# Routing ranks computed in three token groups, two of them inside the attention pipeline, with one-hot work moved to GpSimd

A Trainium2 kernel in raw Bass, reviewed for correctness before it was run.

## The reference

~~~python
import numpy as np
import jax
import jax.numpy as jnp
def _softmax(x, axis=-1):
    return jax.nn.softmax(x, axis=axis)
def _gelu(x):
    return jax.nn.gelu(x, approximate=True)
def _silu(x):
    return jax.nn.silu(x)
def _sigmoid(x):
    return jax.nn.sigmoid(x)
def _layernorm(x, axis=-1, eps=1e-05):
    m = jnp.mean(x, axis=axis, keepdims=True)
    v = jnp.var(x, axis=axis, keepdims=True)
    return (x - m) / jnp.sqrt(v + eps)
def _scatter_add(tgt, idx, src, axis=0):
    return tgt.at[idx].add(src)
def _segment_sum(src, seg, n):
    return jax.ops.segment_sum(src, seg, n)
kernel_name = 'mk_adaln_ffn_d1_seqx_r8_f92179'
def setup_inputs(seed: int=0):
    np.random.seed(seed)
    _w = jnp.asarray
    def _rec_inputs():
        import jax
        import jax.numpy as jnp
        _rk = jax.random.key(seed)
        x = 7.22e-05 + 1 * jax.random.normal(jax.random.fold_in(_rk, 1), (16, 128, 256), jnp.float32)
        _lenS = 128 - jax.random.randint(jax.random.fold_in(_rk, 7), (16,), 0, max(1, 128 // 4) + 1, jnp.int32)
        _lenS2 = 128 - jax.random.randint(jax.random.fold_in(_rk, 8), (16,), 0, max(1, 128 // 4) + 1, jnp.int32)
        cond_2048 = jax.random.bernoulli(jax.random.fold_in(_rk, 11), 0.5063, (16, 256)).astype(jnp.float32)
        return (x, cond_2048)
    x, cond_2048 = _rec_inputs()
    def _L0_cond_setup():
        import jax, jax.numpy as jnp
        import numpy as np
        NH = 8
        NEG = -1e+30
        key = jax.random.key(seed)
        k1, k2, k3, k4 = jax.random.split(key, 4)
        B, D, T = (4, 128, 256)
        x = jax.random.normal(k1, (B, D, T), dtype=jnp.float32)
        mask = jax.random.randint(k2, (B, T), 0, 2).astype(jnp.float32)
        lim = float(np.sqrt(6.0 / (D + D)))
        Wq = jax.random.uniform(k3, (D, D), dtype=jnp.float32, minval=-lim, maxval=lim)
        Wo = jax.random.uniform(k4, (D, D), dtype=jnp.float32, minval=-lim, maxval=lim)
        return {'x': x, 'mask': mask, 'Wq': Wq, 'Wo': Wo}
    _L0_cond_all = _L0_cond_setup()
    _L0_cond_in = {k: v for k, v in _L0_cond_all.items() if k in ('Wq', 'Wo')}
    del _L0_cond_all
    def _L0_ffn_setup():
        import jax, jax.numpy as jnp
        import numpy as np
        B, S, H, I, E = (2, 256, 256, 176, 8)
        TOP_K = 2
        key = jax.random.key(seed)
        k0, k1, k2, k3, k4 = jax.random.split(key, 5)
        scale = float(np.sqrt(2.0 / (H + I)))
        return {'hidden_states': jax.random.normal(k0, (B, S, H), dtype=jnp.float32), 'router_w': jax.random.normal(k1, (E, H), dtype=jnp.float32) * H ** (-0.5), 'gate_w': jax.random.normal(k2, (E, I, H), dtype=jnp.float32) * scale, 'up_w': jax.random.normal(k3, (E, I, H), dtype=jnp.float32) * scale, 'down_w': jax.random.normal(k4, (E, H, I), dtype=jnp.float32) * scale}
    _L0_ffn_all = _L0_ffn_setup()
    _L0_ffn_in = {k: v for k, v in _L0_ffn_all.items() if k in ('router_w', 'gate_w', 'up_w', 'down_w')}
    del _L0_ffn_all
    return {'x': x, 'cond_2048': cond_2048, 'L0_cond_Wq': _L0_cond_in['Wq'], 'L0_cond_Wo': _L0_cond_in['Wo'], 'L0_ffn_router_w': _L0_ffn_in['router_w'], 'L0_ffn_gate_w': _L0_ffn_in['gate_w'], 'L0_ffn_up_w': _L0_ffn_in['up_w'], 'L0_ffn_down_w': _L0_ffn_in['down_w']}
def reference(x, cond_2048, L0_cond_Wq, L0_cond_Wo, L0_ffn_router_w, L0_ffn_gate_w, L0_ffn_up_w, L0_ffn_down_w):
    import jax
    import jax.numpy as jnp
    def _L0_cond_ref(x, mask, Wq, Wo):
        import jax, jax.numpy as jnp
        import numpy as np
        NH = 8
        NEG = -1e+30
        B, D, T = x.shape
        dk = D // NH
        scale = 1.0 / jnp.sqrt(jnp.asarray(dk, x.dtype))
        xt = jnp.transpose(x, (0, 2, 1))
        q = xt @ Wq.T
        qh = q.reshape(B, T, NH, dk).transpose(0, 2, 1, 3)
        scores = scale * jnp.einsum('bhqd,bhkd->bhqk', qh, qh)
        cmask = mask[:, None, None, :]
        rmask = mask[:, None, :, None]
        logits = (scores * cmask + (1.0 - cmask) * NEG) * rmask
        attn = jax.nn.softmax(logits, axis=-1)
        ctx = jnp.einsum('bhqk,bhkd->bhqd', attn, qh)
        ctx = ctx.transpose(0, 2, 1, 3).reshape(B, T, D)
        out = ctx @ Wo.T
        return jnp.transpose(out, (0, 2, 1))
    def _L0_ffn_ref(hidden_states, router_w, gate_w, up_w, down_w):
        import jax, jax.numpy as jnp
        import numpy as np
        B, S, H, I, E = (2, 256, 256, 176, 8)
        TOP_K = 2
        b, s, h = hidden_states.shape
        e = router_w.shape[0]
        x = hidden_states.reshape(-1, h)
        logits = jnp.einsum('th,eh->te', x, router_w)
        top_vals, top_idx = jax.lax.top_k(logits, TOP_K)
        top_w = jax.nn.softmax(top_vals, axis=-1)
        expert = top_idx[:, 0]
        weight = top_w[:, 0]
        gate = jnp.einsum('th,eih->eti', x, gate_w)
        up = jnp.einsum('th,eih->eti', x, up_w)
        act = jax.nn.silu(gate) * up
        out_e = jnp.einsum('eti,ehi->eth', act, down_w)
        combine = jax.nn.one_hot(expert, e, dtype=x.dtype) * weight[:, None]
        out = jnp.einsum('eth,te->th', out_e, combine)
        return out.reshape(b, s, h)
    x = x + _L0_ffn_ref(_L0_cond_ref(x, cond_2048, L0_cond_Wq, L0_cond_Wo), L0_ffn_router_w, L0_ffn_gate_w, L0_ffn_up_w, L0_ffn_down_w)
    return x
_drawn_inputs = setup_inputs
def setup_inputs(seed=0):
    import zlib
    import numpy as np
    out = dict(_drawn_inputs(seed))
    spreads = {}
    factors = {}
    for name, (base, spread) in spreads.items():
        noise = np.random.default_rng([zlib.crc32(name.encode()), seed]).standard_normal(out[name].shape)
        drawn = base * np.exp(spread * noise) if base else spread * noise
        out[name] = jnp.asarray(drawn.astype(out[name].dtype))
    for name, factor in factors.items():
        out[name] = (out[name] * factor).astype(out[name].dtype)
    return out
~~~

## The kernel before

This version passed the check below.

Parts that the change does not touch are left out, as marked.

~~~python
from contextlib import ExitStack
import numpy as np
import concourse.bass as bass
from concourse import mybir
F32 = mybir.dt.float32
BF16 = mybir.dt.bfloat16
I32 = mybir.dt.int32
U32 = mybir.dt.uint32
ALU = mybir.AluOpType
ACT = mybir.ActivationFunctionType
AX = mybir.AxisListType
P = 128
NEG = -1e30
NH = 8
DK = P // NH
SRING = 6
LEFT = (0, 1, 2, 0, 0, 1)
RIGHT = (0, 1, 0, 1, 2, 0)
ROWS = 6 * DK
ROW_MASK = ROWS
ROW_MAX = ROW_MASK + 1
ROWS2 = ROW_MAX + 2
NSTACK = 5
NPARTS = 4
NV = 3
NX = 6
NCOND = 4
def adaln_ffn(nc, x, cond, wqT, wvT, woT, routerT, guT, dnT, out):
    B, D, T = x.shape
    E = routerT.shape[1]
    I2 = guT.shape[2]
    I = I2 // 2
    IR = I - P
    NT = T // P
    VC = 2 * DK
    HG = P // VC
    NG = NH // HG
    TOK = B * D
    NS = TOK // P + E - 1
    HL = T + E
    LG = P
    GATE = HL
    XROW = HL + 1
    ROW = XROW + T
    CX = P + E
    HOT = 11
    assert D == P and NT == 2 and B == 16
    ctx = ExitStack()
    with ctx:
        def sb(name, shape, dt=F32):
            return ctx.enter_context(nc.sbuf_tensor(name, shape, dt))
        def sem(name):
            return ctx.enter_context(nc.semaphore(name))
        def sems(name, n):
            return [sem(f"{name}{i}") for i in range(n)]
        bank = [ctx.enter_context(nc.psum_tensor(f"bank{i}", [P, 512], F32)) for i in range(8)]
        Q, VM, POST, PV = 5, 6, 7, 4
        rows_dram = nc.dram_tensor("rows_dram", [TOK, ROW], F32, kind="Internal").ap()
        ident = sb("ident", [P, P])
        ident_b = sb("ident_b", [P, P], BF16)
        turn_rt = sb("turn_rt", [P, NT, CX])
        before = sb("before", [P, P], BF16)
        ones_b = sb("ones_b", [P, P], BF16)
        iota_col = sb("iota_col", [P, P], BF16)
        iota_e = sb("iota_e", [P, E], U32)
        iota_p = sb("iota_p", [P, B, NS], BF16)
        iota_b = sb("iota_b", [P, B, NS], BF16)
        iota_s = sb("iota_s", [P, B, NS], BF16)
        fill = sb("fill", [P, E, B])
# ... lines 70 to 99 left out
        gap_1 = sb("gap_1", [P, B])
        onehot = sb("onehot", [P, B, E], BF16)
        earlier = sb("earlier", [P, B + 1, E], BF16)
        filled = sb("filled", [P, E, B])
        tiles = sb("tiles", [P, E])
# ... lines 105 to 108 left out
        first_tile = sb("first_tile", [P, B])
        rank_of = sb("rank_of", [P, B, E])
        rank = sb("rank", [P, B])
        rank_i = sb("rank_i", [P, B], I32)
        hi_i = sb("hi_i", [P, B], I32)
        lo_i = sb("lo_i", [P, B], I32)
        rank_hi = sb("rank_hi", [P, B])
        hi = sb("hi", [P, B])
        lo = sb("lo", [P, B])
        lo_hot = sb("lo_hot", [P, B, P], BF16)
        hi_hot = sb("hi_hot", [P, B, NS], BF16)
        cols = sb("cols", [P, B, 2, NS], BF16)
        table = sb("table", [P, NS])
        token = sb("token", [P, NS])
# ... lines 123 to 133 left out
        y_sb = [sb(f"y_sb{r}", [P, T]) for r in range(SRING)]
        consts_made = sem("consts_made")
        iotas_made = sem("iotas_made")
        rows_made = sem("rows_made")
# ... lines 138 to 148 left out
        x_out = sem("x_out")
        q_done = sem("q_done")
        q_copied = sem("q_copied")
        qm_made = sem("qm_made")
        part0_made = sem("part0_made")
# ... lines 154 to 174 left out
        pvT_done = sem("pvT_done")
        recip_done = sem("recip_done")
        norm_done = sem("norm_done")
        cx_done = sem("cx_done")
        cx_copied = sem("cx_copied")
        h_done = sem("h_done")
        h_copied = sem("h_copied")
        h_out = sems("h_out", 3)
        top_made = sem("top_made")
        gap_made = sem("gap_made")
        best_made = sem("best_made")
        onehot_made = sem("onehot_made")
        gap_exp = sem("gap_exp")
        gap_added = sem("gap_added")
        gate_made = sem("gate_made")
        added = sem("added")
        route_step = sem("route_step")
        ranks_done = sem("ranks_done")
        cols_made = sem("cols_made")
        lo_made = sem("lo_made")
        lo_hot_made = sem("lo_hot_made")
        rest_hot_made = sem("rest_hot_made")
        table_done = sem("table_done")
        take_made = sem("take_made")
        put_made = sem("put_made")
        experts_found = sem("experts_found")
        got_in = sems("got_in", SRING)
        g_turned = sem("g_turned")
        g_copied = sem("g_copied")
        gu_done = sem("gu_done")
        silu_done = sem("silu_done")
        act_done = sem("act_done")
        a_turned = sem("a_turned")
        a_copied = sem("a_copied")
        dn_done = sem("dn_done")
        y_done = sem("y_done")
        y_out = sems("y_out", SRING)
        N_EXPERT_DMAS = 14
        STEPS = B + 4
        def there(b):
            return 0 <= b < B
        block = ctx.enter_context(nc.Block())
        @block.gpsimd
        def _(pool):
            g = nc.gpsimd
            g.memset(ident[:, :], 0.0).then_inc(consts_made, 1)
            pool.wait_ge(consts_made, 1)
            g.affine_select(out=ident[:, :], in_=ident[:, :], compare_op=ALU.not_equal, fill=1.0, base=0,
                            pattern=[[-1, P]], channel_multiplier=1).then_inc(consts_made, 1)
            g.memset(v_sb[:, :, :, :, :], 0.0).then_inc(values_made, 1)
            pool.wait_ge(values_made, 1)
            g.memset(v_sb[:, :, :, :, DK:DK + 1], 1.0).then_inc(values_made, 1)
            pool.wait_ge(consts_made, 2)
            g.tensor_copy(ident_b[:, :], ident[:, :]).then_inc(consts_made, 1)
            g.tensor_copy(turn_rt[:, 0, 0:P], ident[:, :]).then_inc(turn_made, 1)
            g.tensor_copy(turn_rt[:, 1, E:CX], ident[:, :]).then_inc(turn_made, 1)
            def make_parts(b):
                k, r = b % 2, b % NPARTS
                pool.wait_ge(q_copied, b)
                pool.wait_ge(cond_all_in[b % NCOND], 16 * (b // NCOND + 1))
                if b == 2:
                    pool.wait_ge(first_parts, 2)
                g.tensor_tensor(qm[:, k, :], q_sb[:, k, :], cond_all[:, b % NCOND, :], ALU.mult).then_inc(qm_made, 1)
                pool.wait_ge(qm_made, b)
                if b >= NPARTS:
                    old = b - NPARTS
                    pool.wait_ge(stack_in[old % NSTACK], 16 * 12 * (old // NSTACK + 1))
                g.tensor_copy(parts[:, r, 0, :], qm[:, k, :]).then_inc(part0_made, 1)
                pool.wait_ge(part0_made, b)
                g.tensor_tensor(rest[:, k, :], qm[:, k, :], parts[:, r, 0, :], ALU.subtract).then_inc(rest_made, 1)
                g.tensor_tensor(parts[:, r, 1, :], qm[:, k, :], parts[:, r, 0, :], ALU.subtract).then_inc(parts_made, 1)
                pool.wait_ge(rest_made, b)
                pool.wait_ge(parts_made, 2 * b - 1)
                g.tensor_tensor(parts[:, r, 2, :], rest[:, k, :], parts[:, r, 1, :], ALU.subtract).then_inc(parts_made, 1)
            def split_max(b):
                k = b % 2
                pool.wait_ge(max_done, NH * (b + 1))
                if b >= 2:
                    pool.wait_ge(max_turned, b - 1)
                g.tensor_copy(max_parts[:, k, :, 0, :], row_max[:, k, :, :]).then_inc(max_hi_made, 1)
                pool.wait_ge(max_hi_made, b + 1)
                g.tensor_tensor(max_parts[:, k, :, 1, :], row_max[:, k, :, :], max_parts[:, k, :, 0, :],
                                ALU.subtract).then_inc(max_lo_made, 1)
            def add_tokens(b):
                pool.wait_ge(onehot_made, b + 1)
                if b > 0:
                    pool.wait_ge(added, b)
                g.tensor_tensor(earlier[:, b + 1, :], earlier[:, b, :], onehot[:, b, :], ALU.add).then_inc(added, 1)
            def add_gap(b):
                pool.wait_ge(gap_exp, b + 1)
                g.tensor_scalar(gap_1[:, b:b + 1], gap_e[:, b:b + 1], 1.0, None, ALU.add).then_inc(gap_added, 1)
            def iota(ap, pattern, base=0, per_partition=0):
                g.iota(ap, pattern, base=base, channel_multiplier=per_partition,
                       allow_small_or_imprecise_dtypes=True).then_inc(iotas_made, 1)
            make_parts(1)
            make_parts(2)
            g.memset(one_e[:, :], 1.0).then_inc(iotas_made, 1)
            g.memset(earlier[:, 0, :], 0.0).then_inc(iotas_made, 1)
            iota(iota_e[:, :], [[1, E]])
            for s in range(STEPS):
                if there(s - 1):
                    split_max(s - 1)
                if there(s + 3):
                    make_parts(s + 3)
                if there(s - 4):
                    add_tokens(s - 4)
                    add_gap(s - 4)
                if s == 1:
                    g.memset(before[:, :], 1.0).then_inc(consts_made, 1)
                    g.memset(ones_b[:, :], 1.0).then_inc(consts_made, 1)
                    pool.wait_ge(consts_made, 5)
                    g.affine_select(out=before[:, :], in_=before[:, :], compare_op=ALU.is_gt, fill=0.0, base=0,
                                    pattern=[[1, P]], channel_multiplier=-1).then_inc(consts_made, 1)
                    iota(iota_col[:, :], [[1, P]])
                if s == 2:
                    iota(iota_p[:, :, :], [[0, B], [0, NS]], 0, 1)
                if s == 3:
                    iota(iota_b[:, :, :], [[1, B], [0, NS]], 1)
                if s == 4:
                    iota(iota_s[:, :, :], [[0, B], [1, NS]])
                if s == 5:
                    iota(fill[:, :, :], [[0, E], [P, B]])
                    iota(tile_e[:, :, :], [[1, NS], [0, E]])
                    pool.wait_ge(iotas_made, 9)
            pool.wait_ge(lo_made, 1)
            for b in range(HOT, B):
                g.tensor_scalar(lo_hot[:, b, :], iota_col[:, :], lo[:, b:b + 1], None, ALU.is_equal).then_inc(rest_hot_made, 1)
            for k in range(3):
                pool.wait_ge(h_out[k], 16 * len(range(k, B, 3)))
            pool.wait_ge(x_out, 16 * B)
            pool.wait_ge(take_made, 1)
            out_rows = out.rearrange("b d t -> (b d) t")
            for n in range(NS + SRING):
                c, m = n % SRING, n - SRING
                if m >= 0:
                    pool.wait_ge(y_done, m + 1)
                    if m == 0:
                        pool.wait_ge(put_made, 1)
                    g.indirect_dma_start(out_rows, bass.IndirectOffsetOnAxis(ap=put_i[:, m:m + 1], axis=0),
                                         y_sb[c][:, :], None, bounds_check=TOK - 1,
                                         oob_is_err=False).then_inc(y_out[c], 16)
                if n < NS:
                    g.indirect_dma_start(got[c][:, :], None, rows_dram[:, :],
                                         bass.IndirectOffsetOnAxis(ap=take_i[:, n:n + 1], axis=0)).then_inc(got_in[c], 16)
            for c in range(SRING):
                pool.wait_ge(y_out[c], 16 * len(range(c, NS, SRING)))
        def load_x(eng, b):
            if b >= NX:
                eng.wait_ge(v_done, b - NX + 1)
            eng.dma_start(x_sb[:, b % NX, :], x[b]).then_inc(x_in[b % NX], 16)
        def load_cond(eng, b):
            if b == NCOND:
                eng.wait_ge(first_masked, 1)
            elif b > NCOND:
                eng.wait_ge(qm_made, b - NCOND)
            eng.dma_start(cond_all[:, b % NCOND, :], cond[b:b + 1, :].to_broadcast([P, T])).then_inc(cond_all_in[b % NCOND], 16)
        def stack_part(eng, b, side, slot):
            part = (LEFT, RIGHT)[side][slot]
# ... lines 333 to 406 left out
        def _(pe):
            t_ = nc.tensor
            def project_q(b):
                pe.wait_ge(x_in[b % NX], 16 * (b // NX + 1))
# ... lines 411 to 414 left out
                else:
                    pe.wait_ge(q_copied, b - 1)
                t_.matmul(bank[Q][:, 0:T], wq_sb[:, :], x_sb[:, b % NX, :], start=True, stop=True).then_inc(q_done, 1)
            def project_v(b):
                if b == 0:
# ... lines 420 to 422 left out
                for k in range(NT):
                    mm = t_.matmul(bank[VM][:, T + k * P:T + (k + 1) * P], x_sb[:, b % NX, k * P:(k + 1) * P], wv_sb[:, :],
                                   start=True, stop=True)
                mm.then_inc(v_done, 1)
            def turn_max(b):
                pe.wait_ge(max_lo_made, b + 1)
                pe.wait_ge(v_copied, b + 1)
                if b == 0:
                    pe.wait_ge(consts_made, 3)
                to = bank[VM][:, :].bitcast(BF16)
                for q in range(NT):
                    mm = t_.transpose(to[0:2 * NH, q * P:(q + 1) * P],
                                      max_parts[:, b % 2, q, :, :].rearrange("p a h -> p (a h)"), ident_b[:, :])
                mm.then_inc(max_turned, 1)
            def scores_for_max(b, h):
# ... lines 438 to 442 left out
                for q in range(NT):
                    mm = t_.matmul(bank[h % 2][:, q * T:(q + 1) * T], stack[k][0:ROWS, 0, h, q * P:(q + 1) * P],
                                   stack[k][0:ROWS, 1, h, :], start=True, stop=True)
                mm.then_inc(s1_done, 1)
            def scores_for_exp(b, h):
# ... lines 448 to 453 left out
                for q in range(NT):
                    mm = t_.matmul(bank[2 + h % 2][:, q * T:(q + 1) * T], stack[k][0:ROWS2, 0, h, q * P:(q + 1) * P],
                                   stack[k][0:ROWS2, 1, h, :], start=True, stop=True)
                mm.then_inc(s2_done, 1)
            def apply_probs(b, g, k):
# ... lines 459 to 464 left out
                for c in range(HG):
                    mm = t_.matmul(bank[PV][c * VC:(c + 1) * VC, g * T:(g + 1) * T], v_sb[:, b % NV, k, HG * g + c, :],
                                   probs[:, HG * g + c, k, :], start=(k == 0), stop=(k == NT - 1))
                if k == NT - 1:
                    mm.then_inc(pv_done, 1)
            def turn_products(b):
# ... lines 471 to 473 left out
                for q in range(NT):
                    for g in range(NG):
                        mm = t_.transpose(bank[POST][:, (q * NG + g) * P:(q * NG + g + 1) * P],
                                          pv_sb[:, g, q * P:(q + 1) * P], ident[:, :])
                mm.then_inc(pvT_done, 1)
            def turn_context(b):
                pe.wait_ge(norm_done, b + 1)
                if b == 0:
                    pe.wait_ge(router_in, 32)
                    pe.wait_ge(turn_made, 2)
                for k in range(NT):
                    mm = t_.matmul(bank[POST][:, k * P:k * P + CX], ctx_sb[:, k, :], turn_rt[:, k, :],
                                   start=(k == 0), stop=(k == NT - 1), skip_group_check=True)
                mm.then_inc(cx_done, 1)
            def project_out(b):
                pe.wait_ge(cx_copied, b + 1)
                if b == 0:
                    pe.wait_ge(wo_in, 16)
                t_.matmul(bank[POST][:, 0:HL], wo_sb[:, :], cx_sb[:, :], start=True, stop=True).then_inc(h_done, 1)
            project_q(0)
            project_q(1)
            project_q(2)
            for s in range(STEPS):
                for h in range(NH):
                    if there(s):
                        scores_for_max(s, h)
                    if there(s - 2):
                        scores_for_exp(s - 2, h)
                    if h in (0, 1) and there(s - 3):
                        apply_probs(s - 3, 1, h)
                    if h == 2:
                        if there(s - 1):
                            turn_max(s - 1)
                        if there(s + 3):
                            project_q(s + 3)
                    if h == 3 and there(s - 3):
                        turn_products(s - 3)
                    if h == 4 and there(s):
                        project_v(s)
                    if h in (5, 6) and there(s - 2):
                        apply_probs(s - 2, 0, h - 5)
                    if h == 5 and there(s - 3):
                        turn_context(s - 3)
                    if h == 7 and there(s - 3):
                        project_out(s - 3)
            pe.wait_ge(added, B)
            pe.wait_ge(consts_made, 6)
            t_.matmul(bank[0][:, 0:B * E], before[:, :], onehot[:, :, :].rearrange("p b e -> p (b e)"), start=True, stop=False)
            t_.matmul(bank[0][:, 0:B * E], ones_b[:, :], earlier[:, 0:B, :].rearrange("p b e -> p (b e)"), start=False, stop=True)
            t_.matmul(bank[1][:, 0:E], ones_b[:, :], earlier[:, B, :], start=True, stop=True).then_inc(ranks_done, 1)
            pe.wait_ge(cols_made, 1)
            order = list(range(HOT, B)) + list(range(HOT))
            pe.wait_ge(rest_hot_made, B - HOT)
            for b in order:
                if b < HOT:
                    pe.wait_ge(lo_hot_made, b + 1)
                mm = t_.matmul(bank[2][:, 0:2 * NS], lo_hot[:, b, :], cols[:, b, :, :].rearrange("p a s -> p (a s)"),
                               start=(b == order[0]), stop=(b == order[-1]))
            mm.then_inc(table_done, 1)
            pe.wait_ge(experts_found, 1)
            pe.wait_ge(experts_in, 16 * N_EXPERT_DMAS)
            def expert_of(n):
                return pe.value_load(expert_i[0:1, n:n + 1], min_val=0, max_val=E - 1)
            def turn_got(n):
                c = n % SRING
                pe.wait_ge(got_in[c], 16 * (n // SRING + 1))
                if n > 0:
                    pe.wait_ge(g_copied, n)
                for k in range(NT):
                    at = k * (P + E)
                    mm = t_.transpose(bank[0][:, k * P:(k + 1) * P], got[c][:, at:at + P], ident[:, :])
                mm.then_inc(g_turned, 1)
            def gate_up(n, e):
                m2 = n % 2
                pe.wait_ge(g_copied, n + 1)
                if n >= 2:
                    pe.wait_ge(act_done, n - 1)
                for k in range(NT):
                    mm = t_.matmul(bank[1 + m2][:, 0:I2], gotT[:, m2, k, :],
                                   gu_sb[:, k, bass.ds(e, 1), :].rearrange("p a i -> p (a i)"),
                                   start=(k == 0), stop=(k == NT - 1))
                mm.then_inc(gu_done, 1)
            def turn_act(n):
                m2 = n % 2
                pe.wait_ge(act_done, n + 1)
                if n > 0:
                    pe.wait_ge(a_copied, n)
                t_.transpose(bank[3][:, 0:P], act_sb[:, m2, 0:P], ident[:, :])
                t_.transpose(bank[3][0:IR, P:2 * P], act_sb[:, m2, P:I], ident[:, :]).then_inc(a_turned, 1)
            def down(n, e):
                m2 = n % 2
                pe.wait_ge(a_copied, n + 1)
                if n >= 2:
                    pe.wait_ge(y_done, n - 1)
                t_.matmul(bank[4 + m2][:, 0:T], actT[:, m2, 0, :],
                          dn_sb[:, bass.ds(e, 1), :].rearrange("p a t -> p (a t)"), start=True, stop=False)
                t_.matmul(bank[4 + m2][:, 0:T], actT[0:IR, m2, 1, :],
                          dn2_sb[:, bass.ds(e, 1), :].rearrange("p a t -> p (a t)"),
                          start=False, stop=True).then_inc(dn_done, 1)
            for n in range(NS + 3):
                if n >= 1 and n - 1 < NS:
                    e_up = expert_of(n - 1)
                if n >= 3:
                    e_down = expert_of(n - 3)
                if n < NS:
                    turn_got(n)
                if n >= 1 and n - 1 < NS:
                    gate_up(n - 1, e_up)
                if n >= 2 and n - 2 < NS:
                    turn_act(n - 2)
                if n >= 3:
                    down(n - 3, e_down)
        @block.scalar
        def _(act):
            a = nc.scalar
            def copy_q(b):
                act.wait_ge(q_done, b + 1)
                if b >= 3:
                    act.wait_ge(qm_made, b - 2)
                a.copy(q_sb[:, b % 2, :], bank[Q][:, 0:T]).then_inc(q_copied, 1)
            def copy_v(b):
                act.wait_ge(v_done, b + 1)
# ... lines 596 to 601 left out
            def exponential(b, h):
                act.wait_ge(s2_done, NH * b + h + 1)
                if h % HG == 0 and b > 0:
                    act.wait_ge(pv_done, NG * (b - 1) + h // HG + 1)
                a.activation(probs[:, h, :, :].rearrange("p k t -> p (k t)"), bank[2 + h % 2][:, 0:NT * T], ACT.Exp,
# ... lines 607 to 642 left out
            for s in range(STEPS):
                for h in range(NH):
# ... lines 645 to 654 left out
                    if h == 2 and there(s + 3):
                        copy_q(s + 3)
                    if h == 3 and there(s - 1):
                        write_max(s - 1)
                    if h == 4 and there(s - 4):
                        exp_gap(s - 4)
                    if h == 5 and there(s):
                        copy_v(s)
                    if h == 6 and there(s - 3):
                        copy_context(s - 3)
            act.wait_ge(gap_exp, B)
# ... lines 666 to 686 left out
        def _(dve):
# ... lines 688 to 691 left out
            minus_rows(0)
            dve.wait_ge(q_done, 1)
            dve.wait_ge(cond_all_in[0], 16)
            v.tensor_tensor(qm[:, 0, :], bank[Q][:, 0:T], cond_all[:, 0, :], ALU.mult).then_inc(first_masked, 1)
            dve.wait_ge(first_masked, 1)
            v.tensor_copy(parts[:, 0, 0, :], qm[:, 0, :]).then_inc(first_hi, 1)
            dve.wait_ge(first_hi, 1)
            v.tensor_tensor(rest[:, 0, :], qm[:, 0, :], parts[:, 0, 0, :], ALU.subtract).then_inc(first_rest, 1)
            v.tensor_tensor(parts[:, 0, 1, :], qm[:, 0, :], parts[:, 0, 0, :], ALU.subtract).then_inc(first_parts, 1)
            dve.wait_ge(first_rest, 1)
            dve.wait_ge(first_parts, 1)
            v.tensor_tensor(parts[:, 0, 2, :], rest[:, 0, :], parts[:, 0, 1, :], ALU.subtract).then_inc(first_parts, 1)
            for k in range(1, NSTACK):
                minus_rows(k)
            dve.wait_ge(cond_in, 16)
            all_heads = cond_sb[:, :].rearrange("b (o t) -> b o t", o=1).to_broadcast([B, NH, T])
            v.tensor_scalar(mask2[:, 0, :, :], all_heads, -NEG, NEG, ALU.mult, ALU.add).then_inc(mask_made, 1)
            v.tensor_copy(mask2[:, 1, :, :], all_heads).then_inc(mask_made, 1)
            def reduce_max(b, h):
                dve.wait_ge(s1_done, NH * b + h + 1)
                if h == 0 and b >= 2:
                    dve.wait_ge(max_lo_made, b - 1)
                v.tensor_reduce(row_max[:, b % 2, :, h:h + 1],
                                bank[h % 2][:, 0:NT * T].rearrange("p (q k) -> p q k", q=NT), AX.X, ALU.max).then_inc(max_done, 1)
            def copy_max(b):
                dve.wait_ge(max_turned, b + 1)
                if b >= 2:
                    dve.wait_ge(max_in[b % 2], 16 * (b // 2))
                v.tensor_copy(max_rows[:, b % 2, :], bank[VM][:, :].bitcast(BF16)[0:2 * NH, 0:T]).then_inc(max_copied, 1)
            def normalize(b):
                dve.wait_ge(pvT_done, b + 1)
                if b > 0:
                    dve.wait_ge(cx_done, b)
                pv = bank[POST][:, :].rearrange("p (g c) -> p g c", c=VC)
                v.reciprocal(rsum[:, :], pv[:, :, DK]).then_inc(recip_done, 1)
                dve.wait_ge(recip_done, b + 1)
                v.tensor_tensor(ctx_sb[:, :, :].rearrange("p k (h c) -> p (k h) c", h=NH), pv[:, :, 0:DK],
                                rsum[:, :].rearrange("p (g o) -> p g o", o=1).to_broadcast([P, NT * NH, DK]),
                                ALU.mult).then_inc(norm_done, 1)
            def logits_of(b):
                return h_sb[:, b % 3, LG:LG + E]
            def find_top(b):
                dve.wait_ge(h_copied, b + 1)
                v.max(out=top[:, b % 2, :], in_=logits_of(b)).then_inc(top_made, 1)
            def find_best(b):
                dve.wait_ge(top_made, b + 1)
                v.tensor_tensor(gap[:, b:b + 1], top[:, b % 2, 1:2], top[:, b % 2, 0:1], ALU.subtract).then_inc(gap_made, 1)
                v.max_index(out=best[:, b % 2, :], in_max=top[:, b % 2, :], in_values=logits_of(b)).then_inc(best_made, 1)
            def mark_best(b):
                dve.wait_ge(best_made, b + 1)
                if b == 0:
                    dve.wait_ge(iotas_made, 3)
                v.tensor_tensor(onehot[:, b, :], iota_e[:, :], best[:, b % 2, 0:1].to_broadcast([P, E]),
                                ALU.is_equal).then_inc(onehot_made, 1)
            def make_gate(b):
                dve.wait_ge(gap_added, b + 1)
                v.reciprocal(h_sb[:, b % 3, GATE:GATE + 1], gap_1[:, b:b + 1]).then_inc(gate_made, 1)
            for s in range(STEPS):
                for h in range(NH):
                    if there(s):
                        reduce_max(s, h)
                    if h == 1 and there(s - 4):
                        find_top(s - 4)
                    if h == 2 and there(s - 1):
                        copy_max(s - 1)
                    if h == 3 and there(s - 4):
                        find_best(s - 4)
                        mark_best(s - 4)
                    if h == 4 and there(s - 3):
                        normalize(s - 3)
                    if h == 6 and there(s - 4):
                        make_gate(s - 4)
            marked = [0]
            def mark(ins):
                marked[0] += 1
                ins.then_inc(route_step, 1)
                return marked[0]
            def need(step):
                dve.wait_ge(route_step, step)
            def per_token(ap, n):
                return ap.rearrange("p (b o) -> p b o", o=1).to_broadcast([P, B, n])
            dve.wait_ge(iotas_made, 9)
            dve.wait_ge(ranks_done, 1)
            is_filled = mark(v.tensor_tensor(filled[:, :, :], bank[1][:, 0:E].rearrange("p (e o) -> p e o", o=1).to_broadcast([P, E, B]),
                                             fill[:, :, :], ALU.is_gt))
            is_rank_of = mark(v.tensor_tensor(rank_of[:, :, :], bank[0][:, 0:B * E].rearrange("p (b e) -> p b e", b=B),
                                              onehot[:, :, :], ALU.mult))
            need(is_filled)
            is_tiles = mark(v.tensor_reduce(tiles[:, :], filled[:, :, :], AX.X, ALU.add))
            need(is_rank_of)
            is_rank = mark(v.tensor_reduce(rank[:, :], rank_of[:, :, :], AX.X, ALU.add))
            need(is_tiles)
            is_tiles_to = mark(v.tensor_tensor_scan(tiles_to[:, :], one_e[:, :], tiles[:, :], 0.0, ALU.mult, ALU.add))
            need(is_rank)
            is_rank_i = mark(v.tensor_copy(rank_i[:, :], rank[:, :]))
            need(is_tiles_to)
            is_start = mark(v.tensor_tensor(start[:, :], tiles_to[:, :], tiles[:, :], ALU.subtract))
            need(is_rank_i)
            is_lo_i = mark(v.tensor_scalar(lo_i[:, :], rank_i[:, :], P - 1, None, ALU.bitwise_and))
            is_hi_i = mark(v.tensor_scalar(hi_i[:, :], rank_i[:, :], 7, None, ALU.logical_shift_right))
            need(is_start)
            is_start_of = mark(v.tensor_tensor(start_of[:, :, :], start[:, :].rearrange("p (o e) -> p o e", o=1).to_broadcast([P, B, E]),
                                               onehot[:, :, :], ALU.mult))
            need(is_lo_i)
            v.tensor_copy(lo[:, :], lo_i[:, :]).then_inc(lo_made, 1)
            need(is_hi_i)
            mark(v.tensor_copy(rank_hi[:, :], hi_i[:, :]))
            need(is_start_of)
            is_first = mark(v.tensor_reduce(first_tile[:, :], start_of[:, :, :], AX.X, ALU.add))
            need(is_first)
            is_hi = mark(v.tensor_tensor(hi[:, :], first_tile[:, :], rank_hi[:, :], ALU.add))
            need(is_hi)
            is_hot = mark(v.tensor_tensor(hi_hot[:, :, :], iota_s[:, :, :], per_token(hi[:, :], NS), ALU.is_equal))
            dve.wait_ge(lo_made, 1)
            for b in range(HOT):
                v.tensor_scalar(lo_hot[:, b, :], iota_col[:, :], lo[:, b:b + 1], None, ALU.is_equal).then_inc(lo_hot_made, 1)
                if b == 0:
                    need(is_hot)
                    v.tensor_tensor(cols[:, :, 0, :], hi_hot[:, :, :], iota_b[:, :, :], ALU.mult)
                    v.tensor_tensor(cols[:, :, 1, :], hi_hot[:, :, :], iota_p[:, :, :], ALU.mult).then_inc(cols_made, 1)
            to_b = tiles_to[0:1, :].rearrange("p (o e) -> p o e", o=1).to_broadcast([1, NS, E])
            is_cmp = mark(v.tensor_tensor(expert_cmp[:, :, :], tile_e[:, :, :], to_b, ALU.is_ge))
            need(is_cmp)
            is_expert = mark(v.tensor_reduce(expert_f[:, :], expert_cmp[:, :, :], AX.X, ALU.add))
            need(is_expert)
            v.tensor_scalar(expert_i[:, :], expert_f[:, :], float(E - 1), None, ALU.min).then_inc(experts_found, 1)
            dve.wait_ge(table_done, 1)
            need(mark(v.tensor_scalar(table[:, :], bank[2][:, 0:NS], float(P), -float(P), ALU.mult, ALU.add)))
            need(mark(v.tensor_tensor(token[:, :], table[:, :], bank[2][:, NS:2 * NS], ALU.add)))
            v.tensor_scalar(take_i[:, :], token[:, :], 0.0, None, ALU.max).then_inc(take_made, 1)
            need(mark(v.tensor_scalar(empty[:, :], token[:, :], 0.0, float(2 * TOK), ALU.is_lt, ALU.mult)))
            v.tensor_tensor(put_i[:, :], token[:, :], empty[:, :], ALU.add).then_inc(put_made, 1)
            for n in range(NS + 3):
                m = n - 1
                if 0 <= m < NS:
                    dve.wait_ge(silu_done, m + 1)
                    if m >= 2:
                        dve.wait_ge(a_turned, m - 1)
                    dve.wait_ge(got_in[m % SRING], 16 * (m // SRING + 1))
                    v.scalar_tensor_tensor(out=act_sb[:, m % 2, :], in0=silu[:, m % 2, :], scalar=got[m % SRING][:, GATE:GATE + 1],
                                           in1=bank[1 + m % 2][:, I:I2], op0=ALU.mult, op1=ALU.mult).then_inc(act_done, 1)
                m = n - 3
                if 0 <= m < NS:
                    c = m % SRING
                    dve.wait_ge(dn_done, m + 1)
                    if m >= SRING:
                        dve.wait_ge(y_out[c], 16 * (m // SRING))
                    v.tensor_tensor(y_sb[c][:, :], bank[4 + m % 2][:, 0:T], got[c][:, XROW:ROW], ALU.add).then_inc(y_done, 1)
def kernel(x, cond_2048, L0_cond_Wq, L0_cond_Wo, L0_ffn_router_w, L0_ffn_gate_w, L0_ffn_up_w, L0_ffn_down_w):
    import numpy as np
# ... lines 842 to 850 left out
    }
    nc = bacc.Bacc("TRN2", target_bir_lowering=False, num_devices=1)
    arrays, args = {}, []
    for name, a in data.items():
        a = np.ascontiguousarray(a)
        arrays[f"in_{name}"] = a
        args.append(nc.dram_tensor(f"in_{name}", a.shape, mb.dt.from_np(a.dtype), kind="ExternalInput").ap())
    args.append(nc.dram_tensor("out_0", x.shape, mb.dt.from_np(x.dtype), kind="ExternalOutput").ap())
    adaln_ffn(nc, *args)
    r = run(nc, [arrays], core_ids=[0])
    return r.results[0]["out_0"]
~~~

## The change

The tail between attention and the expert stage waited for one large rank computation over all 16 batches. This version computes ranks for batches 0–7 at step 12 and for 8–13 at step 18, using the free half of the Q bank, and leaves only 14–15 for the end. GpSimd builds 14 of the 16 `lo_hot` one-hot matrices while the pipeline still runs, and VectorE builds the last two. Expert totals get their own semaphore, `counts_done`.

~~~diff
--- before.py
+++ after.py
@@ -42,9 +42,10 @@
     GATE = HL
     XROW = HL + 1
     ROW = XROW + T
     CX = P + E
-    HOT = 11
+    RANKED = [(0, 8, 12), (8, 14, 18), (14, 16, None)]
+    DVE_HOT = 14
     assert D == P and NT == 2 and B == 16
     ctx = ExitStack()
     with ctx:
         def sb(name, shape, dt=F32):
@@ -189,8 +190,10 @@
         gate_made = sem("gate_made")
         added = sem("added")
         route_step = sem("route_step")
         ranks_done = sem("ranks_done")
+        counts_done = sem("counts_done")
+        rank_hi_made = sem("rank_hi_made")
         cols_made = sem("cols_made")
         lo_made = sem("lo_made")
         lo_hot_made = sem("lo_hot_made")
         rest_hot_made = sem("rest_hot_made")
@@ -265,8 +268,10 @@
                 g.tensor_scalar(gap_1[:, b:b + 1], gap_e[:, b:b + 1], 1.0, None, ALU.add).then_inc(gap_added, 1)
             def iota(ap, pattern, base=0, per_partition=0):
                 g.iota(ap, pattern, base=base, channel_multiplier=per_partition,
                        allow_small_or_imprecise_dtypes=True).then_inc(iotas_made, 1)
+            def mark_lo(b):
+                g.tensor_scalar(lo_hot[:, b, :], iota_col[:, :], lo[:, b:b + 1], None, ALU.is_equal).then_inc(rest_hot_made, 1)
             make_parts(1)
             make_parts(2)
             g.memset(one_e[:, :], 1.0).then_inc(iotas_made, 1)
             g.memset(earlier[:, 0, :], 0.0).then_inc(iotas_made, 1)
@@ -278,8 +283,17 @@
                     make_parts(s + 3)
                 if there(s - 4):
                     add_tokens(s - 4)
                     add_gap(s - 4)
+                if s in (13, 14, 15, 16):
+                    if s == 13:
+                        pool.wait_ge(lo_made, 1)
+                    for b in range(2 * (s - 13), 2 * (s - 12)):
+                        mark_lo(b)
+                if s == 18:
+                    pool.wait_ge(lo_made, 2)
+                    for b in range(8, DVE_HOT):
+                        mark_lo(b)
                 if s == 1:
                     g.memset(before[:, :], 1.0).then_inc(consts_made, 1)
                     g.memset(ones_b[:, :], 1.0).then_inc(consts_made, 1)
                     pool.wait_ge(consts_made, 5)
@@ -295,11 +309,8 @@
                 if s == 5:
                     iota(fill[:, :, :], [[0, E], [P, B]])
                     iota(tile_e[:, :, :], [[1, NS], [0, E]])
                     pool.wait_ge(iotas_made, 9)
-            pool.wait_ge(lo_made, 1)
-            for b in range(HOT, B):
-                g.tensor_scalar(lo_hot[:, b, :], iota_col[:, :], lo[:, b:b + 1], None, ALU.is_equal).then_inc(rest_hot_made, 1)
             for k in range(3):
                 pool.wait_ge(h_out[k], 16 * len(range(k, B, 3)))
             pool.wait_ge(x_out, 16 * B)
             pool.wait_ge(take_made, 1)
@@ -489,8 +500,14 @@
                 pe.wait_ge(cx_copied, b + 1)
                 if b == 0:
                     pe.wait_ge(wo_in, 16)
                 t_.matmul(bank[POST][:, 0:HL], wo_sb[:, :], cx_sb[:, :], start=True, stop=True).then_inc(h_done, 1)
+            def count_earlier(to, a, z):
+                pe.wait_ge(added, z)
+                pe.wait_ge(consts_made, 6)
+                t_.matmul(to, before[:, :], onehot[:, a:z, :].rearrange("p b e -> p (b e)"), start=True, stop=False)
+                t_.matmul(to, ones_b[:, :], earlier[:, a:z, :].rearrange("p b e -> p (b e)"),
+                          start=False, stop=True).then_inc(ranks_done, 1)
             project_q(0)
             project_q(1)
             project_q(2)
             for s in range(STEPS):
@@ -503,8 +520,15 @@
                         apply_probs(s - 3, 1, h)
                     if h == 2:
                         if there(s - 1):
                             turn_max(s - 1)
+                        if s == 12:
+                            pe.wait_ge(q_copied, s + 2)
+                            count_earlier(bank[Q][:, T:T + 8 * E], 0, 8)
+                        if s == 18:
+                            pe.wait_ge(q_copied, B - 1)
+                            pe.wait_ge(lo_made, 1)
+                            count_earlier(bank[Q][:, T:T + 6 * E], 8, 14)
                         if there(s + 3):
                             project_q(s + 3)
                     if h == 3 and there(s - 3):
                         turn_products(s - 3)
@@ -515,21 +539,17 @@
                     if h == 5 and there(s - 3):
                         turn_context(s - 3)
                     if h == 7 and there(s - 3):
                         project_out(s - 3)
-            pe.wait_ge(added, B)
-            pe.wait_ge(consts_made, 6)
-            t_.matmul(bank[0][:, 0:B * E], before[:, :], onehot[:, :, :].rearrange("p b e -> p (b e)"), start=True, stop=False)
-            t_.matmul(bank[0][:, 0:B * E], ones_b[:, :], earlier[:, 0:B, :].rearrange("p b e -> p (b e)"), start=False, stop=True)
-            t_.matmul(bank[1][:, 0:E], ones_b[:, :], earlier[:, B, :], start=True, stop=True).then_inc(ranks_done, 1)
+            count_earlier(bank[0][:, 0:2 * E], 14, B)
+            t_.matmul(bank[1][:, 0:E], ones_b[:, :], earlier[:, B, :], start=True, stop=True).then_inc(counts_done, 1)
+            pe.wait_ge(rest_hot_made, DVE_HOT)
             pe.wait_ge(cols_made, 1)
-            order = list(range(HOT, B)) + list(range(HOT))
-            pe.wait_ge(rest_hot_made, B - HOT)
-            for b in order:
-                if b < HOT:
-                    pe.wait_ge(lo_hot_made, b + 1)
+            for b in range(B):
+                if b >= DVE_HOT:
+                    pe.wait_ge(lo_hot_made, b - DVE_HOT + 1)
                 mm = t_.matmul(bank[2][:, 0:2 * NS], lo_hot[:, b, :], cols[:, b, :, :].rearrange("p a s -> p (a s)"),
-                               start=(b == order[0]), stop=(b == order[-1]))
+                               start=(b == 0), stop=(b == B - 1))
             mm.then_inc(table_done, 1)
             pe.wait_ge(experts_found, 1)
             pe.wait_ge(experts_in, 16 * N_EXPERT_DMAS)
             def expert_of(n):
@@ -745,8 +765,35 @@
                                 ALU.is_equal).then_inc(onehot_made, 1)
             def make_gate(b):
                 dve.wait_ge(gap_added, b + 1)
                 v.reciprocal(h_sb[:, b % 3, GATE:GATE + 1], gap_1[:, b:b + 1]).then_inc(gate_made, 1)
+            marked = [0]
+            def mark(ins):
+                marked[0] += 1
+                ins.then_inc(route_step, 1)
+                return marked[0]
+            def need(step):
+                dve.wait_ge(route_step, step)
+            def per_token(ap, n):
+                return ap.rearrange("p (b o) -> p b o", o=1).to_broadcast([P, B, n])
+            def own_ranks(group, counts):
+                a, z, _ = RANKED[group]
+                if group == 0:
+                    dve.wait_ge(q_done, B)
+                dve.wait_ge(ranks_done, group + 1)
+                need(mark(v.tensor_tensor(rank_of[:, a:z, :], counts.rearrange("p (b e) -> p b e", e=E),
+                                          onehot[:, a:z, :], ALU.mult)))
+                return mark(v.tensor_reduce(rank[:, a:z], rank_of[:, a:z, :], AX.X, ALU.add))
+            def split_ranks(group, is_rank):
+                a, z, _ = RANKED[group]
+                need(is_rank)
+                need(mark(v.tensor_copy(rank_i[:, a:z], rank[:, a:z])))
+                is_lo_i = mark(v.tensor_scalar(lo_i[:, a:z], rank_i[:, a:z], P - 1, None, ALU.bitwise_and))
+                is_hi_i = mark(v.tensor_scalar(hi_i[:, a:z], rank_i[:, a:z], 7, None, ALU.logical_shift_right))
+                need(is_lo_i)
+                v.tensor_copy(lo[:, a:z], lo_i[:, a:z]).then_inc(lo_made, 1)
+                need(is_hi_i)
+                v.tensor_copy(rank_hi[:, a:z], hi_i[:, a:z]).then_inc(rank_hi_made, 1)
             for s in range(STEPS):
                 for h in range(NH):
                     if there(s):
                         reduce_max(s, h)
@@ -760,56 +807,44 @@
                     if h == 4 and there(s - 3):
                         normalize(s - 3)
                     if h == 6 and there(s - 4):
                         make_gate(s - 4)
-            marked = [0]
-            def mark(ins):
-                marked[0] += 1
-                ins.then_inc(route_step, 1)
-                return marked[0]
-            def need(step):
-                dve.wait_ge(route_step, step)
-            def per_token(ap, n):
-                return ap.rearrange("p (b o) -> p b o", o=1).to_broadcast([P, B, n])
+                    if s == 12 and h == 5:
+                        is_rank = own_ranks(0, bank[Q][:, T:T + 8 * E])
+                    if s == 12 and h == 7:
+                        split_ranks(0, is_rank)
+                    if s == 18 and h == 5:
+                        split_ranks(1, own_ranks(1, bank[Q][:, T:T + 6 * E]))
             dve.wait_ge(iotas_made, 9)
-            dve.wait_ge(ranks_done, 1)
+            dve.wait_ge(counts_done, 1)
             is_filled = mark(v.tensor_tensor(filled[:, :, :], bank[1][:, 0:E].rearrange("p (e o) -> p e o", o=1).to_broadcast([P, E, B]),
                                              fill[:, :, :], ALU.is_gt))
-            is_rank_of = mark(v.tensor_tensor(rank_of[:, :, :], bank[0][:, 0:B * E].rearrange("p (b e) -> p b e", b=B),
-                                              onehot[:, :, :], ALU.mult))
+            is_rank = own_ranks(2, bank[0][:, 0:2 * E])
             need(is_filled)
             is_tiles = mark(v.tensor_reduce(tiles[:, :], filled[:, :, :], AX.X, ALU.add))
-            need(is_rank_of)
-            is_rank = mark(v.tensor_reduce(rank[:, :], rank_of[:, :, :], AX.X, ALU.add))
             need(is_tiles)
             is_tiles_to = mark(v.tensor_tensor_scan(tiles_to[:, :], one_e[:, :], tiles[:, :], 0.0, ALU.mult, ALU.add))
-            need(is_rank)
-            is_rank_i = mark(v.tensor_copy(rank_i[:, :], rank[:, :]))
             need(is_tiles_to)
             is_start = mark(v.tensor_tensor(start[:, :], tiles_to[:, :], tiles[:, :], ALU.subtract))
-            need(is_rank_i)
-            is_lo_i = mark(v.tensor_scalar(lo_i[:, :], rank_i[:, :], P - 1, None, ALU.bitwise_and))
-            is_hi_i = mark(v.tensor_scalar(hi_i[:, :], rank_i[:, :], 7, None, ALU.logical_shift_right))
             need(is_start)
             is_start_of = mark(v.tensor_tensor(start_of[:, :, :], start[:, :].rearrange("p (o e) -> p o e", o=1).to_broadcast([P, B, E]),
                                                onehot[:, :, :], ALU.mult))
-            need(is_lo_i)
-            v.tensor_copy(lo[:, :], lo_i[:, :]).then_inc(lo_made, 1)
-            need(is_hi_i)
-            mark(v.tensor_copy(rank_hi[:, :], hi_i[:, :]))
+            split_ranks(2, is_rank)
             need(is_start_of)
             is_first = mark(v.tensor_reduce(first_tile[:, :], start_of[:, :, :], AX.X, ALU.add))
+            dve.wait_ge(rank_hi_made, len(RANKED))
             need(is_first)
             is_hi = mark(v.tensor_tensor(hi[:, :], first_tile[:, :], rank_hi[:, :], ALU.add))
+            dve.wait_ge(lo_made, len(RANKED))
+            v.tensor_scalar(lo_hot[:, DVE_HOT, :], iota_col[:, :], lo[:, DVE_HOT:DVE_HOT + 1], None,
+                            ALU.is_equal).then_inc(lo_hot_made, 1)
             need(is_hi)
             is_hot = mark(v.tensor_tensor(hi_hot[:, :, :], iota_s[:, :, :], per_token(hi[:, :], NS), ALU.is_equal))
-            dve.wait_ge(lo_made, 1)
-            for b in range(HOT):
-                v.tensor_scalar(lo_hot[:, b, :], iota_col[:, :], lo[:, b:b + 1], None, ALU.is_equal).then_inc(lo_hot_made, 1)
-                if b == 0:
-                    need(is_hot)
-                    v.tensor_tensor(cols[:, :, 0, :], hi_hot[:, :, :], iota_b[:, :, :], ALU.mult)
-                    v.tensor_tensor(cols[:, :, 1, :], hi_hot[:, :, :], iota_p[:, :, :], ALU.mult).then_inc(cols_made, 1)
+            v.tensor_scalar(lo_hot[:, DVE_HOT + 1, :], iota_col[:, :], lo[:, DVE_HOT + 1:DVE_HOT + 2], None,
+                            ALU.is_equal).then_inc(lo_hot_made, 1)
+            need(is_hot)
+            v.tensor_tensor(cols[:, :, 0, :], hi_hot[:, :, :], iota_b[:, :, :], ALU.mult)
+            v.tensor_tensor(cols[:, :, 1, :], hi_hot[:, :, :], iota_p[:, :, :], ALU.mult).then_inc(cols_made, 1)
             to_b = tiles_to[0:1, :].rearrange("p (o e) -> p o e", o=1).to_broadcast([1, NS, E])
             is_cmp = mark(v.tensor_tensor(expert_cmp[:, :, :], tile_e[:, :, :], to_b, ALU.is_ge))
             need(is_cmp)
             is_expert = mark(v.tensor_reduce(expert_f[:, :], expert_cmp[:, :, :], AX.X, ALU.add))
~~~

## The check

The check is the build for the chip, then a run in the instruction-level simulator with its race detector on. The run must end, and the outputs must be finite and agree with the reference within bounds. The ways it can end:

A. it passes
B. a data race: two accesses to the same memory (SBUF, PSUM or DRAM) that nothing orders, a PSUM bank conflict among them
C. a semaphore race: a wait that different increments can meet, or an increment or clear that is not ordered with a wait and can change what the wait sees
D. deadlock or hang: instructions wait on each other for ever, whether the build finds the cycle, the simulator stops, or the run times out
E. NaN or inf turns up in an output or on the way
F. wrong values: finite, but they differ from the reference by more than the check allows
G. a read of memory that was never written or still holds another tile's data, or an access out of bounds
H. the build refuses the kernel: no space, an operand or instruction that the hardware rules do not allow, or a check of the builder such as low-precision accumulation
I. the chip stops the program with an error

## The review, before the run

**Bank Q (5), the newly shared bank.** It now holds q in columns 0:256 and counts in 256:320.
- At s=12, `pe.wait_ge(q_copied, s + 2)` waits for 14. `make_parts(1)` waits for `q_copied` 1 and `project_q(b)` for b-1, so `copy_q` starts at b=1 and 14 means `copy_q(14)` has ended. The PE write therefore does not meet the ScalarE read.
- `project_q(15)` then writes columns 0:256 of the same bank with `start=True`. The Trainium skill's PSUM page says this clears written bits and not data, and the count group is already closed. `scores_for_max` already relies on this with two `start=True` halves read together.
- VectorE reads only after `dve.wait_ge(q_done, B)`. There are 16 projections, so the last PE write is complete.
- At s=18, PE rewrites the columns after `q_copied` 15, the maximum reached, and `lo_made` 1. The latter follows the group 0 read of `rank_of` on VectorE.

**Least trusted place.** `own_ranks(0, ...)` and ScalarE's `copy_q(15)` both read bank 5 after `q_done` 16, in disjoint columns. No visible semaphore orders them.
- The same skill page counts read against read on one bank as a collision on silicon.
- No bytes are shared and neither access writes, so an ordinary race rule does not fire.
- An overlap in time is also unlikely. `copy_q(15)` follows `exponential(10,2)` closely. VectorE must first finish `reduce_max(12,5)`, whose scores come after `scores_for_exp(10,4)` and `project_v(12)` on PE. By bank reuse those scores wait for that same exponential. The 512-wide reduction alone outlasts a 256-column copy.
- Waiting for `q_copied` at B-1 would have closed the gap.

**Deadlock, traced by step.**
- PE at s=12 needs `added` 8. GpSimd produces it at s=11 from `mark_best(7)` on VectorE at s=11, h=3. `make_parts(14)` comes before it and needs `copy_q(14)` of s=11. Nothing in that chain needs PE beyond s=12, h=2.
- GpSimd at s=13 waits for `lo_made` 1, which VectorE gives at s=12, h=7.
- PE at s=18 needs `added` 14, from GpSimd at s=17.
- GpSimd at s=18 waits for `lo_made` 2 after `add_gap(14)`, so `make_gate(14)` at h=6 is not starved. VectorE gives `lo_made` 2 at h=5, before `make_gate(14)`.

**Semaphore counts.**
- `rest_hot_made`: 4×2 + 6 = 14, and PE waits for `DVE_HOT` = 14.
- `lo_hot_made`: 2 increments, waits for 1 and 2.
- `lo_made` and `rank_hi_made`: 3 each, final waits 3.
- `ranks_done`: 3, waits 1, 2, 3. `counts_done`: 1.
- `route_step` numbers follow VectorE program order, since every `mark` call is traced where it is issued. Each of these semaphores has one incrementing engine.

**VectorE dependencies on its own results.** `rank_of` → `rank` → `rank_i` → `lo_i`/`hi_i` are each separated by `need`. `lo` and `rank_hi` are waited for by count before `hi` and the last `lo_hot` writes. `hi_hot` waits for `is_hi`, and `cols` waits for `is_hot`.

**Ranges.** `onehot[:, a:z]` and `earlier[:, a:z]` are complete once `added` reaches z. `earlier[:, 0]` is ordered through `iotas_made` 3 and the first `onehot`. The groups cover 0:8, 8:14 and 14:16 without a hole, in disjoint slices of `rank`, `lo` and `rank_hi`. `iota_col` is covered by the GpSimd wait for `iotas_made` 9 at s=5, well before s=13.

**Banks 0, 1 and 2 at the end.** `added` 16 comes after the last `reduce_max` reads of banks 0 and 1. Bank 2 was last read by an exponential that `apply_probs` consumed. VectorE reads banks 0 and 1 only after `counts_done`, when PE has finished both.

**Numerics.** Counts are small integers in bf16 operands with fp32 sums, as before. The summation per batch is unchanged: `before` times `onehot`, plus ones times `earlier`. Table accumulation runs b=0 to 15 with matching start and stop.

**Build.** Two more semaphores, no new tensors, and the same instruction forms on smaller slices.

Chances: A 0.76, B 0.14, C 0.02, D 0.03, E 0.01, F 0.02, G 0.01, H 0.01, I 0.00.

Forecast: A

## The result

The version failed with a data race.

~~~text
PsumBankConflict: PSUM bank conflict (core 0): DVE READ(bank5) and the earlier Activation READ(bank5) both use PSUM bank 5, partitions 0-31, and nothing orders them: the earlier instruction is Activation instruction #224 and engine DVE is only synchronized with Activation instructions through #222. Two engines may not access one 2048-byte PSUM bank within the same 32-partition quadrant at the same time, reads included and whether or not their bytes overlap (here partitions 0-127 on Activation and 0-127 on DVE): the bank is one single-ported RAM per partition and the hardware does not arbitrate. On trn2 the NEFF runs to completion and NRT reports TRAINIUM_NC_ERROR_TYPE_PSUM_COLLISION (NRT_EXEC_COMPLETED_WITH_ERR, code 1004), a colliding read can return corrupted data and a colliding Activation or DVE write is mostly dropped; measured for every pairing of a PE write, an Activation read or write and a DVE read or write in one block, clean across quadrants and across banks. Order the two with a semaphore wait, or put them on different banks. (neuron-cc's scheduler fences such pairs, in a pass concourse does not run; Tile serializes the accesses to each PSUM bank.)
Prior Instruction I-4116 : ACT TensorCopy wait:S[qm_made]>=13 out=[dt.float32@q_sb_set+256:[[512, 128], [1, 256]]] in=[dt.float32@bank5_set:[[512, 128], [1, 256]]]  update:S[q_copied]++1
Current Instruction I-4951 : DVE TensorTensor wait:S[ranks_done]>=1 out=[dt.float32@rank_of_set:[[128, 128], [1, 64]]] in=[dt.float32@bank5_set+256:[[512, 128], [1, 64]], dt.bfloat16@onehot_set:[[128, 128], [1, 64]]] op=AluOpType.mult  update:S[route_step]++1
~~~

## The repair

A later version passed the same check. Against the failing version:

~~~diff
--- before.py
+++ after.py
@@ -772,19 +772,19 @@
                 ins.then_inc(route_step, 1)
                 return marked[0]
             def need(step):
                 dve.wait_ge(route_step, step)
             def per_token(ap, n):
                 return ap.rearrange("p (b o) -> p b o", o=1).to_broadcast([P, B, n])
             def own_ranks(group, counts):
                 a, z, _ = RANKED[group]
                 if group == 0:
-                    dve.wait_ge(q_done, B)
+                    dve.wait_ge(q_copied, B - 1)
                 dve.wait_ge(ranks_done, group + 1)
                 need(mark(v.tensor_tensor(rank_of[:, a:z, :], counts.rearrange("p (b e) -> p b e", e=E),
                                           onehot[:, a:z, :], ALU.mult)))
                 return mark(v.tensor_reduce(rank[:, a:z], rank_of[:, a:z, :], AX.X, ALU.add))
             def split_ranks(group, is_rank):
                 a, z, _ = RANKED[group]
                 need(is_rank)
                 need(mark(v.tensor_copy(rank_i[:, a:z], rank[:, a:z])))
                 is_lo_i = mark(v.tensor_scalar(lo_i[:, a:z], rank_i[:, a:z], P - 1, None, ALU.bitwise_and))
~~~

## Why

**The two accesses.** The tool's prior instruction is the ScalarE copy with `wait:S[qm_made]>=13`, writing `q_sb_set+256`. In `copy_q` the wait is `act.wait_ge(qm_made, b - 2)` and the slot is `b % 2`, so b = 15. It is issued at s = 12, h = 2 by `copy_q(s + 3)`, and it reads `bank[Q][:, 0:T]`.

The current instruction is the VectorE `TensorTensor` with `wait:S[ranks_done]>=1`. It reads 64 columns at `bank5_set+256`, which is `bank[Q][:, T:T + 8 * E]`. That is the multiply in `own_ranks(0, ...)` at s = 12, h = 5. Both accesses cover partitions 0-127 of bank 5.

**Why nothing orders them.** Before this change the visible use of that bank was q alone: PE writes, VectorE reads batch 0 (`first_masked`), a ScalarE copy reads each later batch, and PE waits for the copy. The change puts counts in the free columns and has VectorE read the bank again, with no wait against the last ScalarE copy.

The order of events is:
- On PE at s = 12, `pe.wait_ge(q_copied, s + 2)` waits for 14, the copy of batch 14. Then `count_earlier` writes the counts and `project_q(15)` writes q for batch 15.
- That projection raises `q_done` to 16.
- `copy_q(15)` waits for `q_done` at b + 1 = 16.
- VectorE runs `dve.wait_ge(q_done, B)`, which is also 16, and then waits for `ranks_done` 1. The count group is issued before the projection.

So both readers wait for the same PE increment, and neither waits for the other. The wait on `q_done` orders VectorE after the PE writes and after what PE itself had waited for, `q_copied` 14 included. It says nothing of `copy_q(15)`.

Other chains through PE do give VectorE some ScalarE history. The tool puts that history at #222, while the copy is #224. Which instruction #222 is, the message does not say.

The columns 0:256 and 256:320 do not overlap, and both accesses are reads. That does not help: the message states that two engines may not use one bank in one quadrant at the same time, "reads included and whether or not their bytes overlap".

**The repair.** One line changes: `dve.wait_ge(q_done, B)` becomes `dve.wait_ge(q_copied, B - 1)`.

The visible waits number `q_copied` from batch 1 (`make_parts(1)` waits for 1), so 15 means that `copy_q(15)` has completed. ScalarE alone raises this semaphore in the code printed, and batch 15 is the last.

The old wait is not lost, because `copy_q(15)` itself waited for `q_done` 16. VectorE is therefore after both the last projection and the last copy.

This is a true ordering on completion, so it cures the conflict and does not merely silence the check. The later version passed the same check, which also shows that the new wait is met.

**Group 1** needs no such line. At s = 18 PE waits for `q_copied` 15 before it writes those counts, and VectorE reads only after `ranks_done` 2, so every copy is already behind it.

**What the evidence does not settle.** The tool reports missing order. It does not show that the two reads overlapped in time. Raising the s = 12 PE wait itself to 15 would not work, because `project_q(15)` comes later on PE than that wait (not run).

## On a chip

Yes, if the two reads overlap in time: the Trainium skill's PSUM page says that reads by two engines in one bank and quadrant raise a collision error and mostly return wrong data, even at disjoint columns. Either the last batch's q or the first group's ranks could then be corrupted. Whether they would overlap on a chip in this kernel is not run.

## The review in hindsight

The review named the cause and chose another letter. It marked `own_ranks(0, ...)` against `copy_q(15)` on bank 5 as the place of least trust, wrote "No visible semaphore orders them", and even gave the right cure, waiting for `q_copied` at B-1.

The step that went wrong is "No bytes are shared and neither access writes, so an ordinary race rule does not fire." The check's rules for PSUM were assumed to be byte rules. The outcome list already counted "a PSUM bank conflict among them" as a data race, and the PSUM page includes reads against reads.

The second wrong step is "An overlap in time is also unlikely". The argument about the 512-wide reduction compares durations, and a duration orders nothing. The chain it followed ended at `exponential(10,2)`, an instruction before the copy by the review's own account. Two lines show the gap without a run: `act.wait_ge(q_done, b + 1)` with b = 15 and `dve.wait_ge(q_done, B)` wait for the same value, 16, so neither wait orders one reader after the other, and the review had found no other chain that reaches the copy.

The rest of the review's tracing of counts and deadlocks is consistent with the run of the repaired version, which changed only this wait.

## What to carry to other kernels

When free columns of a PSUM bank are given a new use, list every engine that touches the bank, in any column, and look for an ordering between each pair of accesses by different engines, two readers included. Two engines waiting for the same producer's count are not ordered with each other by those waits. Wait on the other reader's completion semaphore, and check that the other reader's own wait covers the producer's writes. An estimate of which one runs first does not replace that wait.
